# A change to a kernel

A Trainium2 kernel in raw Bass. Each change is traced through the code before it is run; then its result is given, and at the end why.

## The inputs

The reference program's inputs, by name, type and shape:

~~~text
x: float32 [128, 128, 256]
ctx_1024: float32 [128, 128, 256]
mask_BxSxS2_ik1: int32 [128, 128, 128]
L0_attn_w_q: float32 [16, 64, 256]
L0_attn_w_k: float32 [16, 64, 256]
L0_attn_w_v: float32 [16, 64, 256]
L0_attn_w_o: float32 [1024, 256]
L0_xattn_Wq: float32 [256, 256]
L0_xattn_bq: float32 [256]
L0_xattn_Wk: float32 [256, 256]
L0_xattn_bk: float32 [256]
L0_xattn_Wv: float32 [256, 256]
L0_xattn_bv: float32 [256]
L0_xattn_Wo: float32 [256, 256]
L0_xattn_bo: float32 [256]
L0_ffn_router_w0: float32 [256, 32]
L0_ffn_wg0: float32 [32, 256, 128]
L0_ffn_wu0: float32 [32, 256, 128]
L0_ffn_wd0: float32 [32, 128, 256]
L0_ffn_router_w1: float32 [256, 32]
L0_ffn_wg1: float32 [32, 256, 128]
L0_ffn_wu1: float32 [32, 256, 128]
L0_ffn_wd1: float32 [32, 128, 256]
~~~

## The kernel

This version passes the check below. Parts that the changes do not touch are left out, as marked.

~~~python
import math
from contextlib import ExitStack
import concourse.bass as bass
from concourse import mybir
F32 = mybir.dt.float32
F32R = mybir.dt.float32r
BF16 = mybir.dt.bfloat16
I32 = mybir.dt.int32
U32 = mybir.dt.uint32
ALU = mybir.AluOpType
ACT = mybir.ActivationFunctionType
AX = mybir.AxisListType
P = 128
D = 256
KC = D // P
H, DH = 16, 64
# ... lines 17 to 19 left out
XD = D // XH
XPC = P // XD
XHALF = XPC // 2
GH = 4
NG = H // GH
# ... lines 25 to 32 left out
class When:
# ... lines 34 to 36 left out
    def live(self, lag):
        return not isinstance(self.u, int) or self.first <= self.item(lag) < self.last
    def item(self, lag):
        return self.u * self.n + (self.p - lag - self.base)
    def slot(self, lag):
        return (self.p - lag) % self.n
    def among(self, lag, n):
        return isinstance(self.u, int) and self.item(lag) < self.first + n
    def two(self, lag):
        return (self.p - lag) % 2
    def pair(self, lag):
        return self.u * (self.n // 2) + (self.p - lag) // 2
    def pair_slot(self, lag):
        return (self.p - lag) // 2 % 2
# ... lines 51 to 67 left out
def spread(ap, axis, n):
# ... lines 69 to 71 left out
    return a.broadcast_to(shape)
# ... lines 73 to 92 left out
def decoder_layer(nc, xT, x, cT, mask, wq, wk, wv, wo, xwq, xbq, xwk, xbk, xwv, xbv, xwo, xbo,
                  r0, g0, u0, d0, r1, g1, u1, d1, out):
    NB = x.shape[0]
    N = NB * P
    TILES = NB * TOPK + E
# ... lines 98 to 108 left out
    with keep:
# ... lines 110 to 117 left out
        weight = tile(keep, "weight", [P, NB, SLOTS])
# ... lines 119 to 137 left out
        def first_half(eng, half):
            if half:
                eng.wait_ge(moe_in, 2 * CHUNK_LOAD)
            for piece in range(PIECES):
                for c in (0, 1):
                    load_piece(eng, 0, half * HALF + c * CHUNK, CHUNK, piece)
        def tiles_with(b):
            return min(2 * (b + 1) + E, TILES)
        with ExitStack() as one:
# ... lines 147 to 159 left out
            xbv_s, xbo_s = sb("xbv_s", [P, D]), sb("xbo_s", [P, D])
# ... lines 161 to 167 left out
            xT_s = sb("xT_s", [P, KC, 2, P])
            xT_p = [[sb(f"xT{p}{h}", [P, KC, 2, P], F32R) for h in "hl"] for p in (0, 1)]
            x_s = [sb(f"x{p}", [P, D]) for p in (0, 1)]
            cT_s = [sb(f"cT{p}", [P, KC, P]) for p in (0, 1)]
            mask_s = [sb(f"mask{p}", [P, P], I32) for p in (0, 1)]
            xmask = [sb(f"xmask{p}", [P, P]) for p in (0, 1)]
            xqT = [sb(f"xqT{p}", [P, KC, P]) for p in (0, 1)]
            xkD = sb("xkD", [P, 2, KC, XHALF, P])
            xvD = [sb(f"xvD{p}", [P, KC * 2, XHALF * (4 * XD + XD)]) for p in (0, 1)]
            xprob = [sb(f"xprob{p}", [P, GH, P]) for p in (0, 1)]
            probT, xprobT = sb("probT", [P, GH, P]), sb("xprobT", [P, GH, P])
            negmax = [sb(f"negmax{p}", [P, GH]) for p in (0, 1)]
            xnegmax = [sb(f"xnegmax{p}", [P, GH]) for p in (0, 1)]
            total = [sb(f"total{p}", [P, GH]) for p in (0, 1)]
            xtotal = [sb(f"xtotal{p}", [P, GH]) for p in (0, 1)]
            inv, xinv = sb("inv", [P, GH]), sb("xinv", [P, GH])
            yT, xyT = sb("yT", [P, PAIRS, P]), sb("xyT", [P, KC, P])
            yT_p = [sb(f"yT{h}", [P, PAIRS, P], F32R) for h in "hl"]
            sum1, sum2 = sb("sum1", [P, D]), sb("sum2", [P, D])
# ... lines 187 to 193 stand in the diff
            x1T, x2T = sb("x1T", [P, KC, P]), sb("x2T", [P, KC, P])
            top8, top8i = sb("top8", [P, NGRP, 8]), sb("top8i", [P, NGRP, 8], U32)
            below = sb("below", [P, NE + NGRP])
            soft = below
            soft_sum, soft_inv = sb("soft_sum", [P, NGRP]), sb("soft_inv", [P, NGRP])
            choice = [sb(f"choice{p}", [P, NGRP, TOPK]) for p in (0, 1)]
            hot = sb("hot", [P, NGRP, TOPK, E])
            hot_b = sb("hot_b", [P, NGRP, E], BF16)
            hot_rank = hot
            rank_b = sb("rank_b", [P, SLOTS])
            place = [sb(f"place{p}", [P, SLOTS], I32) for p in (0, 1)]
            xrow = [sb(f"xrow{p}", [P, SLOTS, ROW]) for p in (0, 1)]
            blocks, first, beyond, rank_first, new_first, step_first, rows_of = (
                sb(n, [P, NGRP, E]) for n in ("blocks", "first", "beyond", "rank_first", "new_first", "step_first", "rows_of"))
            opened, free_block, same_group = (sb(n, [P, NGRP, 1 + E]) for n in ("opened", "free_block", "same_group"))
            opens = opened[:, :, 1:1 + E]
            SC, T, XT, PV, JB = banks[0:2], banks[2], banks[3], banks[4], banks[5:8]
            SELF, CROSS = slice(0, 2 * P), slice(2 * P, 3 * P)
# ... lines 212 to 214 left out
            weights_in = sem("weights_in")
            consts = sem("consts")
            cleared = sem("cleared")
            xT_in = sem("xT_in")
# ... lines 219 to 227 left out
            mixed, xmixed = sem("mixed"), sem("xmixed")
# ... lines 229 to 236 left out
                sem(n) for n in ("filled", "open_step", "first_ready", "rows_of_ready"))
            inv_ready, xinv_ready = sem("inv_ready"), sem("xinv_ready")
            place_step, norm1_step, norm2_step, var_ready, rsqrt_ready, route_step, weigh_step = (
                sem(n) for n in ("place_step", "norm1_step", "norm2_step", "var_ready", "rsqrt_ready", "route_step", "weigh_step"))
            W_IN = 12 * 16
            PLACED = 16 * SLOTS
            SCATTERS = [(), (), (0, 1), (2, 3)]
            CLEAR = 16 * NGRP
            FIRST_CLEAR, LEAD = -1, 5
            def clear_to(i):
                if i < FIRST_CLEAR:
                    return 0
                n = i - FIRST_CLEAR + 1
                return min(8 * min(n, LEAD) + 2 * max(n - LEAD, 0), TILES)
            def clears_for(b):
                n = 0
                while clear_to(FIRST_CLEAR + n - 1) < tiles_with(b):
                    n += 1
# ... lines 255 to 262 stand in the diff
            def pipeline(eng, iteration):
                for i in range(-4, NB + 5):
                    iteration(at(i, 4, 0, NB))
            def key_slot(b):
                return (0, 1, 0, 2)[b % 4]
            PASSES = ((0, 0), (0, 1), (1, 0))
            def products(name):
                return JB[BANK[name]][:, :].rearrange("p (c b t) -> p c b t", c=2, b=2)
            def queries(t, name):
                c = 2 * int(name[2])
                return qT[:, t.slot(-2):t.slot(-2) + 2, c:c + 2, :].rearrange("p b c t -> p c b t")
            def keys(t, name):
                c = 2 * int(name[2])
                odd = key_slot(t.slot(-2))
                return kT[:, 0:odd + 1:odd, c:c + 2, :].rearrange("p b c t -> p c b t")
            def behind(s, lag):
                return (lag, s - 1) if s else (lag + 1, NG - 1)
            def staging(n):
                if n % 2:
                    return split_s[:, :]
                return xkD[:, :, :, :, :].rearrange("p b m h k -> p (b m h k)")
            def weight_high(copy, eng, n):
                eng.wait_ge(staged[n % 2], 16 * (n // 2 + 1))
                copy(split_weights[n][0][:, :, :].rearrange("p k n -> p (k n)"), staging(n)).then_inc(HIGH_DONE[n][0], 1)
            def weight_low(tensor_tensor, eng, n):
                high, low = (w[:, :, :].rearrange("p k n -> p (k n)") for w in split_weights[n])
                eng.wait_ge(*HIGH_DONE[n])
                tensor_tensor(low, staging(n), high.bitcast(F32), ALU.subtract).then_inc(LOW_DONE[n][0], 1)
            def taken(s):
                return (0, s - 2) if s >= 2 else (1, NG - 2 + s)
            with nc.Block() as block:
                @block.sync
                def _(sp):
                    def load_pair(n):
                        for b in (0, 1):
                            sp.dma_start(xT_s[:, :, b, :], xT[bass.ds(n * 2 + b, 1), :, :].rearrange("o p (k t) -> (o p) k t", k=KC)).then_inc(xT_in, 16)
                    def stage(n, w):
                        if n >= 2:
                            sp.wait_ge(*LOW_DONE[n - 2])
                        sp.dma_start(staging(n), w).then_inc(staged[n % 2], 16)
                    load_pair(0)
                    stage(0, wq)
                    stage(1, wk)
                    for dst, src in ((xwq_s, xwq), (xwk_s, xwk), (xwv_s, xwv), (xwo_s, xwo)):
# ... lines 307 to 320 stand in the diff
                        if t.live(0):
                            wait(sp, made["xv"], t.item(2) + 1)
                            sp.dma_start(cT_s[t.two(0)][:, :, :].rearrange("p k t -> p (k t)"),
                                         cT[bass.ds(t.item(0), 1), :, :].rearrange("o p n -> (o p) n")).then_inc(cT_in[t.two(0)], 16)
                            wait(sp, xmask_ready, t.item(2) + 1)
                            sp.dma_start(mask_s[t.two(0)][:, :],
                                         mask[bass.ds(t.item(0), 1), :, :].rearrange("o p n -> (o p) n")).then_inc(mask_in[t.two(0)], 16)
                        if t.live(-1):
                            wait(sp, x1_ready, t.item(1) + 1)
                            sp.dma_start(x_s[t.two(-1)][:, :],
                                         x[bass.ds(t.item(-1), 1), :, :].rearrange("o p n -> (o p) n")).then_inc(x_in[t.two(-1)], 16)
                        if t.live(3):
                            sp.wait_ge(x2_ready, t.item(3) + 1)
                            sp.dma_start(x2_d[bass.ds(t.item(3) * P, P), :], x2[t.two(3)][:, :]).then_inc(x2_out[t.two(3)], 16)
                        clear_blocks(t.item(0))
                        if t.item(0) == NB - 1:
                            sp.wait_ge(made["v1"], NB)
                            first_half(sp, 0)
                    def clear_blocks(i):
                        first, last = clear_to(i - 1), clear_to(i)
                        if first == last:
                            return
                        if i == FIRST_CLEAR:
                            sp.wait_ge(consts, 1)
                        wait(sp, cleared, CLEAR * (i - FIRST_CLEAR))
                        for xs in xs_d:
                            sp.dma_start(xs[first * P:last * P, :].rearrange("(n p) d -> p n d", p=P),
# ... lines 348 to 359 stand in the diff
                    nc.gpsimd.memset(causal[:, :], 0.0).then_inc(consts, 1)
                    nc.gpsimd.memset(before_b[:, :], -1.0 / P).then_inc(consts, 1)
                    nc.gpsimd.memset(own8[:, :], 1.0).then_inc(consts, 1)
                    nc.gpsimd.iota(code[:, :], pattern=[[1, SLOTS]], base=SPARE * P, channel_multiplier=SLOTS,
                                   allow_small_or_imprecise_dtypes=True).then_inc(consts, 1)
                    nc.gpsimd.iota(iota_e[:, :], pattern=[[1, E]], base=0, channel_multiplier=0,
                                   allow_small_or_imprecise_dtypes=True).then_inc(consts, 1)
                    nc.gpsimd.memset(blocks[:, :, :], 0.0).then_inc(consts, 1)
                    nc.gpsimd.memset(first[:, :, :], 0.0).then_inc(consts, 1)
                    nc.gpsimd.memset(same_group[:, :, 0:1], 0.0).then_inc(consts, 1)
                    nc.gpsimd.memset(same_group[:, :, 1:1 + E], 1.0).then_inc(consts, 1)
                    nc.gpsimd.memset(opened[:, :, 0:1], 0.0).then_inc(consts, 1)
                    for p in (0, 1):
                        nc.gpsimd.memset(xrow[p][:, :, D:ROW], 0.0).then_inc(consts, 1)
                    for p in (0, 1):
                        nc.gpsimd.memset(xvD[p][:, :, :], 0.0).then_inc(consts, 1)
                    nc.gpsimd.memset(picked[:, :], 0.0).then_inc(consts, 1)
                    nc.gpsimd.memset(mv[:, :, :], 1.0).then_inc(consts, 1)
                    nc.gpsimd.memset(minus_half[:, :], -0.5).then_inc(consts, 1)
                    pool.wait_ge(consts, 20)
                    nc.gpsimd.affine_select(out=ident[:, :], in_=ident[:, :], compare_op=ALU.not_equal, fill=1.0,
                                            base=0, pattern=[[-1, P]], channel_multiplier=1).then_inc(consts, 1)
                    nc.gpsimd.affine_select(out=causal[:, :], in_=causal[:, :], compare_op=ALU.is_ge, fill=-BIG,
                                            base=0, pattern=[[-1, P]], channel_multiplier=1).then_inc(consts, 1)
                    nc.gpsimd.affine_select(out=before_b[:, :], in_=before_b[:, :], compare_op=ALU.is_ge, fill=0.0,
                                            base=0, pattern=[[-1, P]], channel_multiplier=1).then_inc(consts, 1)
                    nc.gpsimd.affine_select(out=own8[:, :], in_=own8[:, :], compare_op=ALU.is_ge, fill=0.0,
                                            base=0, pattern=[[-XD, XPC]], channel_multiplier=1).then_inc(consts, 1)
                    pool.wait_ge(consts, 24)
                    nc.gpsimd.affine_select(out=own8[:, :], in_=own8[:, :], compare_op=ALU.is_ge, fill=0.0,
# ... lines 390 to 399 stand in the diff
                            if s == 2 and (t.live(1) or t.live(3)):
                                pool.wait_ge(var_ready, t.item(1) + 1)
                                nc.gpsimd.tensor_tensor(rs[:, :], spread_v[:, :], minus_half[:, :], ALU.pow).then_inc(rsqrt_ready, 1)
                            if t.live(lag):
# ... lines 404 to 416 stand in the diff
                                for m in range(KC):
                                    last = nc.gpsimd.tensor_tensor(keys[:, m, 1:XHALF, :], spread(keys[:, m, 0, :], 1, XHALF - 1),
                                                                   spread(own_head[:, 1:XHALF], 2, P), ALU.mult)
                                last.then_inc(xk_others, 1)
                                pool.wait_ge(xk_others, n + 1)
                                nc.gpsimd.tensor_tensor(keys[:, :, 0, :], keys[:, :, 0, :], spread(own_head[:, 0:1], 2, P).broadcast_to([P, KC, P]),
                                                        ALU.mult).then_inc(xk_ready, 1)
                            if s == 2 and t.live(1):
                                pool.wait_ge(x1_ready, t.item(1) + 1)
                                nc.gpsimd.tensor_tensor(x1b[t.two(1)][:, :], x1[t.two(1)][:, :], xbo_s[:, :], ALU.add).then_inc(x1b_ready, 1)
                            if s == 1 and t.live(4) and t.item(4) < NB - 1:
                                token_rows(t.item(4))
                            if s == 2 and t.live(4):
                                open_blocks(t.item(4))
                            if t.live(5):
                                scatter(t.item(5), s)
                            if s == 3 and t.item(4) == NB - 1:
                                token_rows(t.item(4))
                    def open_blocks(b):
# ... lines 436 to 438 left out
                        steps.done(g.tensor_tensor(new_first[:, :, :], free_block[:, :, 0:E], blocks[:, :, :], ALU.subtract))
                        g.tensor_tensor(blocks[:, :, :], blocks[:, :, :], opens, ALU.add)
                        steps.need(1)
                        steps.done(g.tensor_tensor(step_first[:, :, :], new_first[:, :, :], first[:, :, :], ALU.subtract))
# ... lines 443 to 450 left out
                    def token_rows(b):
                        p = b % 2
                        wait(pool, placed[p], b // 2 * PLACED)
                        pool.wait_ge(x2_ready, b + 1)
                        nc.gpsimd.tensor_copy(xrow[p][:, :, 0:D], spread(x2[p][:, :], 1, SLOTS))
                        nc.gpsimd.tensor_scalar(xrow[p][:, :, CODE], code[:, :], float(b * P * SLOTS), None, ALU.add).then_inc(xrow_ready, 1)
                    def scatter(b, s):
                        p = b % 2
                        if s == 2:
                            pool.wait_ge(xrow_ready, b + 1)
                            pool.wait_ge(place_ready, b + 1)
                            pool.wait_ge(cleared, CLEAR * clears_for(b))
                        for j in SCATTERS[s]:
                            nc.gpsimd.indirect_dma_start(
                                xs_d[j // TOPK][:, :], bass.IndirectOffsetOnAxis(ap=place[p][:, j:j + 1].bitcast(U32), axis=0),
                                xrow[p][:, j, :], None).then_inc(placed[p], 16)
                    pipeline(pool, iteration)
                    for p in (0, 1):
# ... lines 469 to 476 stand in the diff
                    def chunks(out_ap, lhs, rhs, n=KC):
                        for k in range(n):
                            last = nc.tensor.matmul(out_ap, lhs(k), rhs(k), start=(k == 0), stop=(k == n - 1))
                        return last
                    def split_chunks(out_ap, lhs, rhs, n):
                        todo = [(k, *hs) for k in range(n) for hs in PASSES]
                        for i, (k, a, b) in enumerate(todo):
                            last = nc.tensor.matmul(out_ap, lhs(a, k), rhs(b, k), start=(i == 0), stop=(i == len(todo) - 1))
                        return last
                    def job(t, n):
                        step, name, lag, col = JOBS[n]
                        if not t.live(lag):
                            return
                        for prior, count in bank_before(t, n):
                            wait(pe, moved[prior], count)
                        o, p = JB[BANK[name]][:, col:], t.two(lag)
                        if name in QK:
                            w = wk_s if t.p % 2 else wq_s
                            xp = xT_p[t.pair_slot(lag)]
                            weight_parts(t, lag, t.p % 2, first=t.p % 2)
                            pe.wait_ge(x_split, t.pair(lag) + 1)
# ... lines 498 to 501 left out
                        elif name in ("v0", "v1"):
                            f = 512 * int(name[1])
                            weight_parts(t, lag, 2)
                            xp = xT_p[t.pair_slot(lag)]
                            last = split_chunks(o[:, :], lambda h, k: xp[h][:, k, t.two(lag), :], lambda h, k: wv_s[h][:, k, f:f + 512], KC)
                        elif name == "o1":
                            weight_parts(t, lag, 3)
                            pe.wait_ge(y_split, (t.item(lag) + 1) * NG)
                            last = split_chunks(o[:, 0:D], lambda h, c: yT_p[h][:, c, :], lambda h, c: wo_s[h][:, c, :], PAIRS)
                        elif name == "o2":
                            pe.wait_ge(xyT_in, (t.item(lag) + 1) * NG)
# ... lines 513 to 517 left out
                                last = nc.tensor.transpose(o[:, k * P:(k + 1) * P], src[:, k * P:(k + 1) * P], ident[:, :])
                        elif name in ("xq", "xk"):
                            if name == "xq":
                                pe.wait_ge(moved["x1t"], t.item(lag) + 1)
                                w, r = xwq_s, x1T
                            else:
                                pe.wait_ge(cT_in[p], (t.pair(lag) + 1) * 16)
                                w, r = xwk_s, cT_s[p]
                            for m in range(KC):
                                last = chunks(o[:, m * P:(m + 1) * P], lambda k: w[:, k, m * P:(m + 1) * P], lambda k: r[:, k, :])
                        elif name == "route":
                            pe.wait_ge(moved["x2t"], t.item(lag) + 1)
                            last = chunks(o[:, 0:NE], lambda k: x2T[:, k, :], lambda k: router_s[:, k, :])
                        elif name == "rank":
                            pe.wait_ge(hot_ready, t.item(lag) + 1)
                            nc.tensor.matmul(o[:, 0:NE], before_b[:, :], hot_b[:, :, :].rearrange("p g e -> p (g e)"), start=True, stop=False)
                            nc.tensor.matmul(o[:, 0:NE], ones_b[:, :], picked[:, :], start=False, stop=True)
                            last = nc.tensor.matmul(o[:, NE:2 * NE], ones_b[:, :], picked[:, :], start=True, stop=True)
                        else:
# ... lines 537 to 542 stand in the diff
                                if s == 0:
                                    for n in QK:
                                        pe.wait_ge(moved[n], t.item(0) + (2 - p))
                            if t.live(0) or t.live(2):
                                wait(pe, maxed, min(t.item(0), NB) * NG + (s if t.live(0) else 0))
                                wait(pe, xmaxed, t.item(2) * NG + s)
                            if t.live(0):
                                for h in range(GH):
                                    c = s * GH // 2 + h // 2
                                    last = nc.tensor.matmul(SELF_SCORES[h], qT[HALVES[h % 2], t.slot(0), c, :], kT[HALVES[h % 2], key_slot(t.slot(0)), c, :],
                                                            start=True, stop=True)
                            if t.live(2):
                                p = t.two(2)
                                if s == 0:
                                    pe.wait_ge(moved["xq"], t.item(2) + 1)
                                    pe.wait_ge(xk_ready, t.item(2) + 1)
                                c, a = divmod(s, XH // GH // KC)
                                for half in HALVES:
                                    last = nc.tensor.matmul(SC[half.start // DH][:, 2 * P:4 * P], xqT[p][half, c, :],
# ... lines 562 to 566 left out
                            if t.live(lag):
                                pe.wait_ge(normed, t.item(lag) * NG + (g + 1))
                                wait(pe, probT_in, t.item(lag) * NG + g)
# ... lines 570 to 572 left out
                            if t.live(xlag):
                                pe.wait_ge(xnormed, t.item(xlag) * NG + (xg + 1))
                                wait(pe, xprobT_in, t.item(xlag) * NG + xg)
# ... lines 576 to 581 left out
                            if t.live(lag):
                                pe.wait_ge(probT_in, t.item(lag) * NG + (g + 1))
                                wait(pe, yT_in, t.item(lag) * NG + g)
                            if t.live(xlag):
                                pe.wait_ge(xprobT_in, t.item(xlag) * NG + (xg + 1))
                                wait(pe, xyT_in, t.item(xlag) * NG + xg)
                            if t.live(lag):
                                if g == 0:
                                    pe.wait_ge(moved["v0"], t.item(lag) + 1)
                                    pe.wait_ge(moved["v1"], t.item(lag) + 1)
                                v = v_s[t.two(lag)]
                                for h in range(GH):
                                    f = (g * GH + h) * DH
                                    r = DH * (h % 2)
                                    last = nc.tensor.matmul(PV[r:r + DH, (h // 2) * P:(h // 2 + 1) * P], v[:, f:f + DH], probT[:, h, :],
                                                            start=True, stop=True)
                                last.then_inc(mixed, 1)
                            if t.live(xlag):
                                if xg == 0:
                                    pe.wait_ge(moved["xv"], t.item(xlag) + 1)
                                c, a = divmod(xg, XH // GH // KC)
                                for b in (0, 1):
                                    for half in (0, 1):
                                        j, r = 2 * a + b, half * P // 2
                                        last = nc.tensor.matmul(PV[r:r + P // 2, CROSS], xvD[t.two(xlag)][:, 2 * c + half, j * 4 * XD:(j + 1) * 4 * XD],
                                                                xprobT[:, 2 * half + b, :], start=(b == 0), stop=(b == 1))
                                last.then_inc(xmixed, 1)
# ... lines 609 to 617 stand in the diff
                                                        accum_out=acc[:, h:h + 1])
                        return last
                    def iteration(t):
                        for s in range(NG):
                            lag, g = behind(s, 0)
                            xlag, xg = behind(s, 2)
                            if s == 1 and t.live(1):
                                if t.among(1, 1):
                                    act.wait_ge(split_low, 2)
                                act.wait_ge(made["xk"], t.item(1) + 1)
                                for m in range(KC):
                                    last = nc.scalar.activation(xkD[:, t.two(1), m, 0, :], JB[BANK["xk"]][:, m * P:(m + 1) * P], ACT.Identity,
                                                                bias=xbk_s[:, m:m + 1])
                                last.then_inc(moved["xk"], 1)
                            if t.live(lag):
                                act.wait_ge(turned, t.item(lag) * NG + (g + 1))
                                nc.scalar.copy(probT[:, :, :].rearrange("p h q -> p (h q)"), T[:, :]).then_inc(probT_in, 1)
                            if t.live(xlag):
                                act.wait_ge(xturned, t.item(xlag) * NG + (xg + 1))
                                nc.scalar.copy(xprobT[:, :, :].rearrange("p h q -> p (h q)"), XT[:, :]).then_inc(xprobT_in, 1)
                            if t.live(0):
                                act.wait_ge(maxed, t.item(0) * NG + (s + 1))
# ... lines 640 to 647 left out
                            if t.live(2):
                                act.wait_ge(xmaxed, t.item(2) * NG + (s + 1))
# ... lines 650 to 655 left out
                                    act.wait_ge(made["v1"], t.item(-1) + 1)
                                    nc.scalar.copy(v_s[t.two(-1)][:, 512:1024], JB[BANK["v1"]][:, :]).then_inc(moved["v1"], 1)
                                if t.live(3):
                                    act.wait_ge(moved["route"], t.item(3) + 1)
                                    nc.scalar.activation(soft[:, :], below[:, :], ACT.Exp).then_inc(soft_ready, 1)
                            if t.live(lag):
                                act.wait_ge(mixed, t.item(lag) * NG + (g + 1))
                            if t.live(xlag):
                                act.wait_ge(xmixed, t.item(xlag) * NG + (xg + 1))
                            if t.live(lag):
                                wait(act, y_split, t.item(lag) * NG + (g + 1 - NG))
                                nc.scalar.copy(yT[:, 2 * g:2 * g + 2, :].rearrange("p c q -> p (c q)"), PV[:, SELF]).then_inc(yT_in, 1)
                            if t.live(xlag):
                                c, a = divmod(xg, XH // GH // KC)
                                for half in HALVES:
                                    pair = slice(half.start + 2 * XD * a, half.start + 2 * XD * (a + 1))
                                    last = nc.scalar.copy(xyT[pair, c, :], PV[pair, CROSS])
                                last.then_inc(xyT_in, 1)
# ... lines 674 to 683 stand in the diff
                                                                  ALU.add, ALU.min, least[:, h:h + 1])
                        return last
                    def normalise(t, s, between=None):
                        if t.live(0):
                            dve.wait_ge(exped, t.item(0) * NG + (s + 1))
                            nc.vector.reciprocal(inv[:, :], total[s % 2][:, :]).then_inc(inv_ready, 1)
                            dve.wait_ge(inv_ready, t.item(0) * NG + (s + 1))
                            nc.vector.tensor_tensor(prob[s % 2][:, :, :], prob[s % 2][:, :, :], spread(inv[:, :], 2, P), ALU.mult).then_inc(normed, 1)
                        if between:
                            between()
                        if t.live(2):
                            dve.wait_ge(xexped, t.item(2) * NG + (s + 1))
                            nc.vector.reciprocal(xinv[:, :], xtotal[s % 2][:, :]).then_inc(xinv_ready, 1)
                            dve.wait_ge(xinv_ready, t.item(2) * NG + (s + 1))
                            nc.vector.tensor_tensor(xprob[s % 2][:, :, :], xprob[s % 2][:, :, :], spread(xinv[:, :], 2, P), ALU.mult).then_inc(xnormed, 1)
                    def pair_products(t, s):
                        if t.live(-2):
                            n = QK[s + 1]
# ... lines 702 to 706 left out
                    def norms_begin(t):
# ... lines 708 to 712 left out
                        if two_:
                            steps2 = Steps(dve, norm2_step, 2, t.item(3))
                            dve.wait_ge(x1b_ready, t.item(3) + 1)
                            nc.vector.tensor_tensor(sum2[:, :], JB[BANK["o2"]][:, 0:D], x1b[t.two(3)][:, :], ALU.add).then_inc(moved["o2"], 1)
# ... lines 717 to 722 left out
                        if two_:
                            dve.wait_ge(moved["o2"], t.item(3) + 1)
                            steps2.done(nc.vector.bn_stats(stats[:, 1, :], sum2[:, :]))
                        if one_:
                            steps1 = Steps(dve, norm1_step, 2, t.item(1))
                            dve.wait_ge(made["o1"], t.item(1) + 1)
                            dve.wait_ge(x_in[t.two(1)], (t.pair(1) + 1) * 16)
                            nc.vector.tensor_tensor(sum1[:, :], JB[BANK["o1"]][:, 0:D], x_s[t.two(1)][:, :], ALU.add).then_inc(moved["o1"], 1)
# ... lines 731 to 737 left out
                        if one_:
                            dve.wait_ge(moved["o1"], t.item(1) + 1)
                            steps1.done(nc.vector.bn_stats(stats[:, 0, :], sum1[:, :]))
# ... lines 741 to 748 left out
                    def norms_end(t):
# ... lines 750 to 752 left out
                        if two_:
# ... lines 754 to 756 left out
                            nc.vector.tensor_scalar(x2[b % 2][:, :], sum2[:, :], mv[:, 1, 0:1], rs[:, 1:2],
                                                    ALU.subtract, ALU.mult).then_inc(x2_ready, 1)
                        if one_:
                            nc.vector.tensor_scalar(x1[t.two(1)][:, :], sum1[:, :], mv[:, 0, 0:1], rs[:, 0:1],
                                                    ALU.subtract, ALU.mult).then_inc(x1_ready, 1)
# ... lines 762 to 776 left out
                    def top_two(t):
# ... lines 778 to 787 left out
                        steps.done(nc.vector.tensor_tensor(below[:, NE:NE + NGRP], top8[:, :, 1], top8[:, :, 0], ALU.subtract))
                        nc.vector.tensor_tensor(below[:, 0:NE].rearrange("p (g e) -> p g e", g=NGRP), lg,
                                                top8[:, :, 0:1].broadcast_to([P, NGRP, E]), ALU.subtract).then_inc(moved["route"], 1)
# ... lines 791 to 799 left out
                        steps.done(nc.vector.tensor_tensor(hot[:, :, :, :].rearrange("p g k e -> p (g k) e"), spread(iota_e[:, :], 1, SLOTS),
                                                           spread(choice[b % 2][:, :, :].rearrange("p g k -> p (g k)"), 2, E), ALU.is_equal))
                        dve.wait_ge(soft_ready, b + 1)
                        steps.done(nc.vector.tensor_reduce(soft_sum[:, :], soft[:, 0:NE].rearrange("p (g e) -> p g e", g=NGRP), AX.X, ALU.add))
                        steps.need(1)
                        steps.done(nc.vector.tensor_tensor(hot_b[:, :, :], hot[:, :, 0, :], hot[:, :, 1, :], ALU.add))
                        steps.need(2)
                        steps.done(nc.vector.reciprocal(soft_inv[:, :], soft_sum[:, :]))
                        steps.need(3)
                        nc.vector.tensor_tensor(picked[:, :], picked[:, :], hot_b[:, :, :].rearrange("p g e -> p (g e)"), ALU.add).then_inc(hot_ready, 1)
                        steps.need(4)
                        nc.vector.tensor_scalar(w_batch[:, :, 0], soft_inv[:, :], 1.0 / NGRP, None, ALU.mult)
                        nc.vector.scalar_tensor_tensor(w_batch[:, :, 1], soft[:, NE:NE + NGRP], 1.0 / NGRP, soft_inv[:, :], ALU.mult, ALU.mult)
                    def iteration(t):
                        for s in range(NG):
                            lag, g = taken(s)
                            if t.live(lag):
                                c = slice(2 * g, 2 * g + 2)
                                dve.wait_ge(yT_in, t.item(lag) * NG + (g + 1))
# ... lines 819 to 829 stand in the diff
                                wait(dve, turned, t.item(0) * NG + (s - 1))
                                masked(prob[s % 2], SELF_SCORES, causal, negmax[s % 2]).then_inc(maxed, 1)
                            if t.live(2):
                                if s == 0:
                                    dve.wait_ge(xmask_ready, t.item(2) + 1)
                                wait(dve, xturned, t.item(2) * NG + (s - 1))
                                masked(xprob[s % 2], CROSS_SCORES, xmask[t.two(2)], xnegmax[s % 2]).then_inc(xmaxed, 1)
                            if s == 0:
                                place_tokens(t)
                                weigh(t)
                                normalise(t, s, lambda: pair_products(t, s))
                            if s == 1:
                                normalise(t, s)
                                norms_begin(t)
                            if s == 2:
                                norms_end(t)
                                normalise(t, s, lambda: pair_products(t, s))
                            if s == 3:
                                joined = [(n, lg) for n, lg in (("x1t", 1), ("x2t", 3)) if t.live(lg)]
# ... lines 849 to 863 left out
                                if t.live(1):
                                    dve.wait_ge(made["xv"], t.item(1) + 1)
                                    nc.vector.tensor_tensor(
                                        xvD[t.two(1)][:, :, :].rearrange("p h (j d) -> p h j d", j=XHALF)[:, :, :, 0:XD],
                                        JB[BANK["xv"]][:, 0:D].rearrange("p (h j d) -> p h j d", h=2 * KC, j=XHALF),
                                        xbv_s[:, :].rearrange("p (h j d) -> p h j d", h=2 * KC, j=XHALF), ALU.add).then_inc(moved["xv"], 1)
                                if t.live(1):
                                    dve.wait_ge(mask_in[t.two(1)], (t.pair(1) + 1) * 16)
# ... lines 872 to 874 left out
        with ExitStack() as two:
# ... lines 876 to 896 left out
            to = sb("to", [P, NTO], I32)
# ... lines 898 to 926 left out
            def combined(n, group=None):
                for g in range(NGRP):
                    b, odd = divmod(n - g * TILES - FIRST, 2)
                    if not odd and 0 <= b < NB and group in (None, g):
                        return g, b, g * NB + b
                return None
            with nc.Block() as block:
                @block.sync
                def _(sp):
# ... lines 936 to 962 left out
                    for p in range(NS):
                        sp.wait_ge(stored[p], 16 * (NGRP * NB // NS))
# ... lines 965 to 1072 left out
                def _(dve):
# ... lines 1074 to 1089 left out
                    def iteration(t, n):
# ... lines 1091 to 1126 left out
                        if last:
# ... lines 1128 to 1130 left out
                            v.tensor_scalar(s[:, :], s[:, :], mv2[:, r, 0:1], rstd[:, r:r + 1], ALU.subtract, ALU.mult).then_inc(out_ready, 1)
                    tiles(iteration)
_INS = ["xT", "x", "cT", "mask", "wq", "wk", "wv", "wo", "xwq", "xbq", "xwk", "xbk", "xwv", "xbv", "xwo", "xbo",
        "r0", "g0", "u0", "d0", "r1", "g1", "u1", "d1"]
def kernel(x, ctx_1024, mask_BxSxS2_ik1, L0_attn_w_q, L0_attn_w_k, L0_attn_w_v, L0_attn_w_o, L0_xattn_Wq, L0_xattn_bq,
# ... lines 1136 to 1152 left out
    arrays = dict(
# ... lines 1154 to 1157 left out
        xbk=column(L0_xattn_bk), xwv=by_partition(np.asarray(L0_xattn_Wv).T), xbv=one_row(L0_xattn_bv),
        xwo=by_partition(np.asarray(L0_xattn_Wo).T), xbo=one_row(L0_xattn_bo),
# ... lines 1160 to 1167 left out
~~~

## The check

Each version is built for the chip and then run in the instruction-level simulator with its race detector on. The run must end, and the outputs must be finite and agree with the reference within bounds. A version can fail by a data race, a semaphore race, a deadlock, NaN or inf, wrong values, a read of memory that it has not written, or a refusal by the build. The simulator fills memory that was never written with NaN and refuses most reads of bytes that still belong to an earlier tile. The race detector takes semaphore waits and drains, with what follows from them, as order. Queue order serves between TensorE's matmuls and transposes, except in the row-tile case below; on another engine it does not order a compute instruction's write after an earlier compute instruction's read, whatever the distance. It also counts as data races, when nothing orders them, two engines on one PSUM bank and 32-partition quadrant, reads included; two matmuls from different row tiles of one tiling mode into one bank and quadrant; and two Pool instructions in which different Q7 cores both read or both write the same 16 partitions, the cores being counted from each operand's start partition. A wait on an engine's compute instruction covers its earlier compute instructions. Most reads of SBUF or PSUM bytes last written under another tensor's name are refused, padding included.

## Change 1, to the kernel above

~~~diff
--- before.py
+++ after.py
@@ -187,7 +187,6 @@
             stats, mv = sb("stats", [P, 2, 6]), sb("mv", [P, 2, 2])
             spread_v, rs = sb("spread_v", [P, 2]), sb("rs", [P, 2])
             minus_half = sb("minus_half", [P, 2])
-            bias_row = [sum1[0:1, :], sum2[0:1, :]]
             x1 = [sb(f"x1_{p}", [P, D]) for p in (0, 1)]
             x1b = [sb(f"x1b_{p}", [P, D]) for p in (0, 1)]
             x2 = [sb(f"x2_{p}", [P, D]) for p in (0, 1)]
@@ -255,8 +254,8 @@
                 return n
             staged = [sem(f"staged{p}") for p in (0, 1)]
             split_first, split_high, split_low = sem("split_first"), sem("split_high"), sem("split_low")
-            HIGH_DONE = [(split_first, 1), (split_first, 3), (split_high, 1), (split_high, 2)]
-            LOW_DONE = [(split_first, 2), (split_first, 4), (split_low, 1), (split_low, 2)]
+            HIGH_DONE = [(split_first, 1), (split_high, 1), (split_high, 2), (split_high, 3)]
+            LOW_DONE = [(split_first, 2), (split_first, 3), (split_low, 1), (split_low, 2)]
             split_weights = (wq_s, wk_s, wv_s, wo_s)
             xk_others, xk_ready = sem("xk_others"), sem("xk_ready")
             x_high, x_split, y_high, y_split = sem("x_high"), sem("x_split"), sem("y_high"), sem("y_split")
@@ -307,14 +306,17 @@
                         sp.dma_start(dst[:, :, :].rearrange("p k n -> p (k n)"), src).then_inc(weights_in, 16)
                     for dst, src in ((xbq_s[:, :], xbq), (xbk_s[:, :], xbk)):
                         sp.dma_start(dst, src).then_inc(weights_in, 16)
-                    sp.dma_start(bias_row[0], xbv).then_inc(weights_in, 16)
-                    sp.dma_start(bias_row[1], xbo).then_inc(weights_in, 16)
+                    sp.dma_start(xbv_s[:, :], xbv.broadcast_to([P, D])).then_inc(weights_in, 16)
+                    sp.dma_start(xbo_s[:, :], xbo.broadcast_to([P, D])).then_inc(weights_in, 16)
                     for k in range(KC):
                         for g, r in enumerate((r0, r1)):
                             sp.dma_start(router_s[:, k, g * E:(g + 1) * E], r[k * P:(k + 1) * P, :]).then_inc(weights_in, 16)
                     stage(2, wv)
                     stage(3, wo)
                     def iteration(t):
+                        if t.item(0) == NB + 1:
+                            sp.wait_ge(mixed, NB * NG)
+                            first_half(sp, 1)
                         if t.p % 2 == 0 and t.live(-4) and not t.among(-4, 2):
                             sp.wait_ge(x_split, t.pair(-4))
                             load_pair(t.pair(-4))
@@ -348,12 +350,14 @@
                                          blank[:, :, :].broadcast_to([P, last - first, ROW])).then_inc(cleared, 16)
                     pipeline(sp, iteration)
                     sp.wait_ge(cleared, CLEAR * clears_for(NB - 1))
-                    sp.wait_ge(mixed, NB * NG)
-                    first_half(sp, 1)
                     for p in (0, 1):
                         sp.wait_ge(x2_out[p], 16 * (NB // 2))
                 @block.gpsimd
                 def _(pool):
+                    def x_low(pair):
+                        p = pair % 2
+                        pool.wait_ge(x_high, pair + 1)
+                        nc.gpsimd.tensor_tensor(xT_p[p][1][:, :, :, :], xT_s[:, :, :, :], xT_p[p][0][:, :, :, :].bitcast(F32), ALU.subtract).then_inc(x_split, 1)
                     nc.gpsimd.memset(blank[:, :, :], 0.0).then_inc(consts, 1)
                     nc.gpsimd.memset(ident[:, :], 0.0).then_inc(consts, 1)
                     nc.gpsimd.memset(ones_b[:, :], 1.0 / P).then_inc(consts, 1)
@@ -390,10 +394,11 @@
                                             base=XD - 1, pattern=[[XD, XPC]], channel_multiplier=-1).then_inc(consts, 1)
                     pool.wait_ge(consts, 25)
                     nc.gpsimd.tensor_tensor(own_head[:, :], own8[:, 0:XHALF], own8[:, XHALF:XPC], ALU.add).then_inc(consts, 1)
+                    pool.wait_ge(consts, 26)
+                    x_low(0)
+                    for n in (2, 3):
+                        weight_low(nc.gpsimd.tensor_tensor, pool, n)
                     pool.wait_ge(weights_in, W_IN)
-                    nc.gpsimd.partition_broadcast(xbv_s[:, :], bias_row[0]).then_inc(consts, 1)
-                    nc.gpsimd.partition_broadcast(xbo_s[:, :], bias_row[1]).then_inc(consts, 1)
-                    pool.wait_ge(consts, 28)
                     def iteration(t):
                         for s in range(NG):
                             lag, g = taken(s)
@@ -404,13 +409,8 @@
                                 c = slice(2 * g, 2 * g + 2)
                                 pool.wait_ge(y_high, t.item(lag) * NG + (g + 1))
                                 nc.gpsimd.tensor_tensor(yT_p[1][:, c, :], yT[:, c, :], yT_p[0][:, c, :].bitcast(F32), ALU.subtract).then_inc(y_split, 1)
-                            if s == 0 and t.p % 2 and t.live(-3):
-                                p = t.pair_slot(-3)
-                                pool.wait_ge(x_high, t.pair(-3) + 1)
-                                nc.gpsimd.tensor_tensor(xT_p[p][1][:, :, :, :], xT_s[:, :, :, :], xT_p[p][0][:, :, :, :].bitcast(F32), ALU.subtract).then_inc(x_split, 1)
-                                if t.among(-3, 1):
-                                    for n in (2, 3):
-                                        weight_low(nc.gpsimd.tensor_tensor, pool, n)
+                            if s == 0 and t.p % 2 and t.live(-3) and not t.among(-3, 1):
+                                x_low(t.pair(-3))
                             if s == 1 and t.live(1):
                                 keys, n = xkD[:, t.two(1), :, :, :], t.item(1)
                                 pool.wait_ge(moved["xk"], n + 1)
@@ -469,8 +469,6 @@
                         pool.wait_ge(placed[p], PLACED * (NB // 2))
                 @block.tensor
                 def _(pe):
-                    pe.wait_ge(weights_in, W_IN)
-                    pe.wait_ge(consts, 28)
                     def weight_parts(t, lag, number, first=0):
                         if t.among(lag, first + 1):
                             pe.wait_ge(*LOW_DONE[number])
@@ -537,6 +535,9 @@
                             last = chunks(o[:, 0:D], lambda k: cT_s[p][:, k, :], lambda k: xwv_s[:, k, :])
                         last.then_inc(made[name], 1)
                     def iteration(t):
+                        if t.item(0) == 0:
+                            pe.wait_ge(weights_in, W_IN)
+                            pe.wait_ge(consts, 26)
                         for s in range(NG):
                             if t.live(0):
                                 p = t.two(0)
@@ -609,9 +610,10 @@
                     pipeline(pe, iteration)
                 @block.scalar
                 def _(act):
-                    for n in (2, 3):
+                    for n in (1, 2, 3):
                         weight_high(nc.scalar.copy, act, n)
-                    act.wait_ge(consts, 28)
+                    act.wait_ge(weights_in, W_IN)
+                    act.wait_ge(consts, 26)
                     def exponentials(dst, src_bias, acc):
                         for h in range(GH):
                             last = nc.scalar.activation(dst[:, h, :], dst[:, h, :], ACT.Exp, bias=src_bias[:, h:h + 1], scale=-1.0,
@@ -674,10 +676,15 @@
                     pipeline(act, iteration)
                 @block.vector
                 def _(dve):
+                    def x_split_high(pair):
+                        dve.wait_ge(xT_in, (pair + 1) * 32)
+                        nc.vector.tensor_copy(xT_p[pair % 2][0][:, :, :, :], xT_s[:, :, :, :]).then_inc(x_high, 1)
+                    x_split_high(0)
+                    weight_high(nc.vector.tensor_copy, dve, 0)
                     for n in (0, 1):
-                        weight_high(nc.vector.tensor_copy, dve, n)
                         weight_low(nc.vector.tensor_tensor, dve, n)
-                    dve.wait_ge(consts, 28)
+                    dve.wait_ge(weights_in, W_IN)
+                    dve.wait_ge(consts, 26)
                     def masked(dst, heads, bias, least):
                         for h in range(GH):
                             last = nc.vector.tensor_tensor_reduce(dst[:, h, :], heads[h], bias[:, :], -1.0, float("inf"),
@@ -819,11 +826,9 @@
                                 if g == 0:
                                     wait(dve, made["o1"], t.item(lag))
                                 nc.vector.tensor_copy(yT_p[0][:, c, :], yT[:, c, :]).then_inc(y_high, 1)
-                            if s == 0 and t.p % 2 and t.live(-3):
-                                p = t.pair_slot(-3)
-                                dve.wait_ge(xT_in, (t.pair(-3) + 1) * 32)
+                            if s == 0 and t.p % 2 and t.live(-3) and not t.among(-3, 1):
                                 wait(dve, made["v1"], t.item(-1))
-                                nc.vector.tensor_copy(xT_p[p][0][:, :, :, :], xT_s[:, :, :, :]).then_inc(x_high, 1)
+                                x_split_high(t.pair(-3))
                             if t.live(0) or t.live(2):
                                 dve.wait_ge(scores, t.item(0) * NG + (s + 1))
                             if t.live(0):
~~~

### Trace

1. The hunks in order.
 - `bias_row` is dropped: views of row 0 of `sum1` and `sum2`.
 - `HIGH_DONE`/`LOW_DONE` are renumbered over `split_first`, `split_high`, `split_low`.
 - SP loads `xbv_s` and `xbo_s` by broadcast DMA (`weights_in`).
 - `first_half(sp, 1)` moves from after SP's pipeline to the head of the iteration with `t.item(0) == NB + 1`.
 - Pool gains `x_low`, with `x_low(0)` and `weight_low` of 2 and 3 before its pipeline; two `partition_broadcast` go, and `consts` ends at 26.
 - Pool's in-loop low split skips pair 0.
 - PE's opening waits move into the iteration with `t.item(0) == 0`.
 - ACT takes `weight_high` of 1, 2 and 3, and waits on `weights_in` and 26.
 - DVE takes `x_split_high(0)`, high 0, low 0 and low 1, then the same two waits.
 - DVE's in-loop high split skips pair 0.

2. Bias rows. The old route wrote `sum1[0:1, :]` and broadcast it on Pool. The new line is `sp.dma_start(xbv_s[:, :], xbv.broadcast_to([P, D]))`. The old DMA filled a [1, D] destination from `xbv`, so the source is one row and the partition step becomes 0. Is a repeating source legal? The Trainium skill, on DMA, warns about a destination that names an element twice and says that a source may repeat. The destination names each of 128 × 256 elements once. `broadcast_to` is already used on a DMA source in `clear_blocks`, on a tile's view; here it is called on the argument itself, whose type is not printed.

3. Who reads those rows? DVE reads `xbv_s` in the `xv` add and Pool reads `xbo_s` for `x1b`. DVE has `dve.wait_ge(weights_in, W_IN)` and Pool keeps its own wait. The count is four cross weights, two biases, two broadcasts and KC·2 = 4 router pieces: 12 increments of 16, which equals `W_IN = 12 * 16`. Both waits need the full total, so no partial DMA completion can meet them. `sum1` and `sum2` are first written whole by DVE adds, so losing the row writes leaves nothing unwritten.

4. The `consts` total. Memsets and iotas: blank, ident, ones_b, causal, before_b, own8, code, iota_e (8), blocks, first, two of same_group, opened (13), two xrow, two xvD (17), picked, mv, minus_half (20). Four affine selects give 24, the second on own8 gives 25, own_head gives 26. Every printed final wait now says 26, and Pool's own waits at 20, 24 and 25 are unmoved. SP's wait on 1 is still met by `blank`, because `x_low` is only a definition in front of it.

5. The split counters. Increments by engine: DVE raises `split_first` for high 0 (1), low 0 (2), low 1 (3). ACT raises `split_high` for 1, 2, 3 to 1, 2, 3. Pool raises `split_low` for 2, 3 to 1, 2. The tables read high (first 1), (high 1), (high 2), (high 3) and low (first 2), (first 3), (low 1), (low 2). They agree, and each semaphore has one incrementing engine that runs in the stated order, so no wait can be met by a different mix.

6. Can a staging buffer be overwritten early? `stage(2)` refills xkD after `split_first >= 2`. Low 0 waited for high 0, and both are DVE reads, so both are covered. `stage(3)` refills `split_s` after `split_first >= 3`. That is low 1 on DVE, which waited `split_high >= 1`, so ACT's read of `split_s` is covered as well. The move of high 1 to ACT is therefore ordered through low 1.

7. Is there a cycle at start-up? DVE waits `xT_in` 32 and `staged[0]` 16, both issued first by SP. ACT high 1 waits `staged[1]` 16. DVE low 1 then runs. SP issues stage 2 after low 0 and stage 3 after low 1. ACT high 2 needs `staged[0]` 32 and high 3 needs `staged[1]` 32. Pool needs `x_high` 1, then `split_high` 2, then 3. SP's `weights_in` loads stand before stage 2, so the later waits of DVE, ACT and Pool depend only on DMAs already issued. The chain closes without a loop.

8. xkD as cross keys. ACT writes it at its first item after `act.wait_ge(split_low, 2)`, now the end of low 3, hence also of low 2 on Pool. ACT's own high 2 precedes Pool's low 2 through `split_high` 2, so its read is covered by more than queue order. Pool's writes follow `moved["xk"]`.

9. Pairs of xT. Iteration −3 has u = −1, p = 1: `pair(-3)` = −2 + 2 = 0, item 0, so `among(-3, 1)` is true and the pair is skipped. Iteration −1 gives p = 3 and pair −2 + 3 = 1; iteration 1 gives pair 2. Slot `pair % 2` equals `pair_slot` because u·2 is even. SP loads pair 1 at iteration −2 after `x_split >= 1`, which follows both reads of `xT_s`. Pair 2 overwrites slot 0 at iteration 1 after `made["v1"]` reaches 2, so items 0 and 1 are finished; Pool's low part follows through `x_high` 3. The last pair follows the same arithmetic.

10. PE before item 0. Which operands does it touch without `weights_in` or `consts`? The query and key jobs wait `x_split` and `weight_parts`: `split_first` 2 for wq, 3 for wk. Low 1 waited for ACT's high 1, so both parts of wk are covered. `v0`/`v1` wait `split_low` 1, which followed `split_high` 2. Nothing here reads ident, the router or the cross weights. In the printed jobs, those readers wait on cross or later stages, live only from item 0 on; the `JOBS` table is left out. At item 0 both waits stand at the head of the iteration, before scores and transposes.

11. The early `first_half(sp, 1)`. Could it block SP into a cycle? At iteration NB SP already waits `x2_ready` for item NB − 3, namely NB − 2. At NB + 1 it waits `mixed >= NB * NG`. With `behind`, a row's last group comes at s = 0 of the next iteration, so the last self product needs no SP work from iteration NB + 1. The inner wait `moe_in` 2·CHUNK_LOAD is fed by half 0, issued at NB − 1. The later x2 stores come only after this, and nothing they feed is needed for `mixed`. No cycle.

12. Is its destination free? Formerly SP had first waited `x2_ready` NB at iteration NB + 2 and all clears, so the old order was stronger than the one written wait. Now `mixed` is the stated guard, with `x2_ready` only NB − 2. It covers PE's earlier instructions and what they waited for, so v_s, qT, kT and the transposed self probabilities are done. Buffers used later, such as wo or yT_p, would not be covered. The allocation lines and `load_piece` are left out, so which bytes half 1 takes cannot be read. Nothing printed places a later-used buffer under it.

13. A correction to step 5's scope: high 1 is read by PE as well as low 1, and `LOW_DONE[1]` is a DVE counter. Step 10 closes that through DVE's wait on `split_high`.

14. Weighing. Counters, start-up chain, bias loads and pair indexing all close. The riskiest new access is the earlier half 1 load, closed by `sp.wait_ge(mixed, NB * NG)` as far as the printed lines go; a data race there is the chief remaining way to fail. The forecast is that the version passes.

Verdict before the run: it passes the check (chance of passing: 77 in 100).

### Result

The version passed the check. It also gave the right result on a Trainium2 chip.

## Why change 1 passed

A near version failed with a semaphore race:

~~~text
SemaphoreRace: Activation (I-42969) increments semaphore 183:split_first from 2 to 3 and is not ordered after DVE (I-54884)'s wait for it >= 1, which can be met by DVE (I-54882) (incremented it to 1) and also by this update: on hardware the wait may pass after either.
~~~

From that version to this one:

~~~diff
--- before.py
+++ after.py
@@ -255,6 +255,6 @@
             staged = [sem(f"staged{p}") for p in (0, 1)]
             split_first, split_high, split_low = sem("split_first"), sem("split_high"), sem("split_low")
-            HIGH_DONE = [(split_first, 1), (split_first, 3), (split_high, 1), (split_high, 2)]
-            LOW_DONE = [(split_first, 2), (split_first, 4), (split_low, 1), (split_low, 2)]
+            HIGH_DONE = [(split_first, 1), (split_high, 1), (split_high, 2), (split_high, 3)]
+            LOW_DONE = [(split_first, 2), (split_first, 3), (split_low, 1), (split_low, 2)]
             split_weights = (wq_s, wk_s, wv_s, wo_s)
             xk_others, xk_ready = sem("xk_others"), sem("xk_ready")
~~~

The easiest place to break was the start-up count. The change moves `weight_high` of weight 1 from DVE to ACT, so two engines now work through the splits of weights 0 and 1. DVE's low 0 waits for its own high 0 with `eng.wait_ge(*HIGH_DONE[n])`, that is, `split_first >= 1`.

What keeps it right is `HIGH_DONE = [(split_first, 1), (split_high, 1), (split_high, 2), (split_high, 3)]`. ACT counts only on `split_high`, Pool on `split_low`, and `split_first` is raised by DVE alone: high 0, low 0, low 1. `LOW_DONE[1]` is accordingly `(split_first, 3)`.

The near version still had `(split_first, 3)` and `(split_first, 4)` for weight 1. ACT's high 1 then raised `split_first` too. The message names that update (I-42969), the DVE wait for 1 (I-54884) and the meant increment (I-54882), most likely high 0. Weight 1 has its own staging buffer, so ACT could go first and release low 0 before high 0 finished. The deciding rule, that a wait must not be satisfiable by a second increment unordered with the intended one, comes from the message. The Trainium skill's Vector page adds that a read after a write on that engine needs a semaphore, so a stale read of the high part would be possible on a chip (not run).

The trace in hindsight. Step 5 decided it: it listed each semaphore's increments by engine and found one incrementing engine apiece, exactly what the near version lacked. Step 6's release of `split_s` and step 7's chain recount correctly.

Step 10 rested partly on the omitted `JOBS` table, step 11 partly on left-out matmul lines, and step 12 on the omitted allocations and `load_piece`; step 2 left the argument's type open. The pass settles for the simulator that the broadcast source builds, that no cycle arises, and that half 1's earlier load meets no reported race. The chip run adds a right result, not proof of every order.

To carry over. When a change moves an instruction that increments a shared counting semaphore to another engine, list every increment of that semaphore by engine, and check that no wait's count can be reached by an increment unordered with the intended one.
